# A change to a kernel

A Trainium2 kernel in Tile. Each change is traced through the code before it is run; then its result is given, and at the end why.

## The inputs

From the reference program:

~~~python
kernel_name = 'mk_gps_d1_gnn_r8_efc6e2'
~~~

The reference program's inputs, by name, type and shape:

~~~text
x: float32 [12500, 256]
src: int32 [200000]
dst: int32 [200000]
L0_gnn_Wl0: float32 [256, 256]
L0_gnn_bl0: float32 [256]
L0_gnn_Wr0: float32 [256, 256]
L0_gnn_Wl1: float32 [256, 256]
L0_gnn_bl1: float32 [256]
L0_gnn_Wr1: float32 [256, 256]
L0_gnn_Wl2: float32 [256, 256]
L0_gnn_bl2: float32 [256]
L0_gnn_Wr2: float32 [256, 256]
L0_mix_W_qkv: float32 [256, 384]
L0_mix_W_out: float32 [128, 256]
L0_mix_b_out: float32 [256]
L0_ffn_router_w: float32 [8, 256]
L0_ffn_w1: float32 [8, 256, 256]
L0_ffn_b1: float32 [8, 256]
L0_ffn_w2: float32 [8, 256, 256]
L0_ffn_b2: float32 [8, 256]
~~~

## The kernel

This version passes the check below. Parts that the changes do not touch are left out, as marked.

~~~python
import math
import struct
from collections import deque
from contextlib import ExitStack
import concourse.bass as bass
import concourse.tile as tile
from concourse import mybir
from concourse._compat import with_exitstack
F32 = mybir.dt.float32
BF = mybir.dt.bfloat16
I32 = mybir.dt.int32
U16 = mybir.dt.uint16
U32 = mybir.dt.uint32
AF = mybir.ActivationFunctionType
OP = mybir.AluOpType
AX = mybir.AxisListType
DVE = mybir.EngineType.DVE
PE = mybir.EngineType.PE
SYNC = mybir.DependencyInfo(mybir.DependencyClass.Sync, mybir.DependencyReason.DATA)
PSUM = bass.MemoryType.PSUM
DRAM = bass.MemoryType.DRAM
P = 128
D = 256
HEADS = 4
HD = 32
NE = 8
EPS = 1e-5
SLOPE = 0.01
G = 4
RING, SHARED = (4, 6, 4), (1, 2, 2)
W = D + 1
AHEAD = 8
EARLY = 16
MSGS, PARTED = 32, 24
FEW = 4
HOTS = 3
BACK = 4
PAIRS = 3
LAST = 1
DENSE = 2 * PAIRS
SPAN = 3
TILES = 2
REST = 2
SHARE = (1.1, 0.95, 1.12)
@with_exitstack
def gps_kernel(ctx: ExitStack, tc: tile.TileContext, x, src, dst, wlr, bl, wq, wk, wv,
               w_out, b_out, rw, w1, b1, w2, b2, out):
    nc = tc.nc
    N = x.shape[0]
    E = src.shape[0]
    NB = (N + P - 1) // P
    tail = N - (NB - 1) * P
    EP = max(p for p in range(1, P + 1) if E % p == 0)
    EC = E // EP
    NCH = max(c for c in range(1, 6) if EC % c == 0)
    CW = EC // NCH
    NS = (E + NB * (P - 1)) // P
    FEWER = NB - DENSE
    MORE = NB - 2 * LAST
    falling, group_of = [], []
    SMALL = FEWER - 4
    for r0, r1, most in ((0, SMALL, G), (SMALL, NB, 2)):
        for r in range(r0, r1, most):
            n = min(most, r1 - r)
            group_of.extend([len(falling)] * n)
            falling.append((NB - r - n, n))
    NG = len(falling)
    NC = (NS + P - 1) // P
    FAR = 1 << 21
    def ends_by(r, sign=1):
        p = 1 - math.sqrt((NB - r) * P / (NB * P)) if r < NB else 1.0
        spread = math.sqrt(E * p * (1 - p)) / P
        return int(E * p / P + r / 2 + sign * (4.5 * math.hypot(spread, math.sqrt(r / 12)) + 2))
    due = [min((ends_by(r + 1) + FEW - 1) // FEW * FEW, NS) for r in range(NB)]
    NBIN = (NB + SPAN - 1) // SPAN
    PARTS = P // NBIN
    RUNS = (P + PARTS - 1) // PARTS
    ROWS = PARTS * NBIN
    def stretch(k):
        def first(b):
            p = math.sqrt(b * P / (NB * P))
            return E * p, 4.5 * math.sqrt(E * p * (1 - p))
# ... lines 83 to 94 left out
    def word(hi):
        return struct.unpack("<f", struct.pack("<I", hi << 16))[0]
    SRC0, NONE = 0x1000, 0x0800
    consts = ctx.enter_context(tc.tile_pool(name="consts", bufs=1))
    dram = ctx.enter_context(tc.tile_pool(name="dram", bufs=1, space=DRAM))
    edges = dram.tile([E + P, 2], I32, name="edges")
    y_tab = [dram.tile([NB * P, D], F32, name=f"y{i}") for i in range(3)]
    y_parts = dram.tile([NB * P, 3 * D], BF, name="y_parts")
    z_tab = [dram.tile([NB * P, D], F32, name=f"z{i}") for i in range(3)]
    xT_tab = dram.tile([P, 2, NB * P], F32, name="xT_tab")
    xa_tab = dram.tile([NB * P, D], F32, name="xa_tab")
    counts = [dram.tile([NB * P, 2 * P], F32, name=f"counts{k}") for k in range(PAIRS)]
    by_source = [dram.tile([PARTS * RUNS * ((w + 7) // 8 * 8 + run), 1], F32, name=f"by_source{k}")
                 for k, (_, w, run, _) in enumerate(stretches)]
    run_at = [dram.tile([P, NBIN], I32, name=f"run_at{k}") for k in range(PAIRS)]
    def rows(t, b, n):
        return t[b * P:(b + n) * P, :].rearrange("(j p) d -> p j d", p=P)
    def load_x(t, b, n):
        if b + n < NB or tail == P:
            nc.sync.dma_start(t[:, :n, :], rows(x, b, n))
            return
        nc.vector.memset(t, 0.0)
        if n > 1:
            nc.sync.dma_start(t[:, :n - 1, :], rows(x, b, n - 1))
        nc.sync.dma_start(t[:tail, n - 1, :], x[N - tail:N, :])
    def spread(t):
        return bass.AP(tensor=t.tensor, offset=t.offset,
                       ap=[[0, P], [D, t.shape[0]], [1, D]])
    diff = consts.tile([P, P], I32, name="diff")
    nc.gpsimd.iota(diff, pattern=[[1, P]], base=0, channel_multiplier=-1)
    ident = consts.tile([P, P], F32, name="ident")
    nc.vector.tensor_scalar(ident, diff, 0.0, None, op0=OP.is_equal)
    cols = consts.tile([P, P], F32, name="cols")
    nc.gpsimd.iota(cols, pattern=[[1, P]], base=0, channel_multiplier=0,
                   allow_small_or_imprecise_dtypes=True)
    ones = consts.tile([P, P], F32, name="ones")
    nc.vector.memset(ones, 1.0)
    due_sb = consts.tile([1, NB], F32, name="due_sb")
    for r in range(NB):
        nc.gpsimd.memset(due_sb[:, r:r + 1], float(due[r]))
    eps = consts.tile([P, 1], F32, name="eps")
    nc.vector.memset(eps, EPS)
    bl_sb = consts.tile([P, 3, D], F32, name="bl_sb")
    bo_sb = consts.tile([P, 1, D], F32, name="bo_sb")
    m2_sb = consts.tile([P, 2, D], F32, name="m2_sb")
    wlr_sb = consts.tile([P, 3, 2, 2 * D], F32, name="wlr_sb")
    wq_sb = consts.tile([P, 2, HEADS * HD], F32, name="wq_sb")
    wk_sb = consts.tile([P, 2, HEADS * HD], F32, name="wk_sb")
    wv_sb = consts.tile([P, 2, HEADS * HD], F32, name="wv_sb")
    wo_sb = consts.tile([P, D], F32, name="wo_sb")
    slot_stack = ctx.enter_context(ExitStack())
    slotp = slot_stack.enter_context(tc.tile_pool(name="slotp", bufs=1, side="right"))
    words = [slotp.tile([P, (w + 7) // 8 * 8], F32, name=f"words{k}")
             for k, (_, w, _, _) in enumerate(stretches)]
    where = slotp.tile([1, NS], I32, name="where")
    other = slotp.tile([1, 1], I32, name="other")
    src_of = slotp.tile([P, NC * P], I32, name="src_of")
    dst_of = slotp.tile([P, NC * P], F32, name="dst_of")
    def norm_stats(pool, t, n):
        st = pool.tile([P, G, nc.vector.BN_STATS_DIM], F32, name="st")
        mv = pool.tile([P, G, nc.vector.BN_AGGR_DIM], F32, name="mv")
        for j in range(n):
            nc.vector.bn_stats(st[:, j, :], t[:, j, :])
            nc.vector.bn_aggr(mv[:, j, :], st[:, j, :])
        rs = pool.tile([P, G], F32, name="rs")
        nc.scalar.activation(rs[:, :n], mv[:, :n, 1], AF.Sqrt, bias=eps)
        return mv, rs
    def normed(o, t, mv, rs, n):
        nc.vector.reciprocal(rs[:, :n], rs[:, :n])
        for j in range(n):
            nc.vector.tensor_scalar(o[:, j, :], t[:, j, :], mv[:, j, 0:1], rs[:, j:j + 1],
                                    op0=OP.subtract, op1=OP.mult)
    def linear(psum, bufs, pool, layer, w, hT, b, n, parts=None):
        for j0 in range(0, n, 2):
            ps = []
            for j in range(j0, min(j0 + 2, n)):
                p = psum.tile([P, 2 * D], F32, name="p_mm", tag="p_mm", bufs=bufs)
                for k in range(2):
                    nc.tensor.matmul(p, hT[:, k, j * P:(j + 1) * P], w[:, k, :],
                                     start=(k == 0), stop=(k == 1))
                ps.append(p)
            yz = pool.tile([P, 2, 2 * D], F32, name="yz", tag="t_b")
            m = len(ps)
            if parts:
                y3 = parts.tile([P, 2, 3, D], BF, name="y3", bufs=2)
                whole_y = parts.tile([P, 2, D], F32, name="whole_y", bufs=2)
# ... lines 181 to 197 left out
    with ExitStack() as first:
        sort = first.enter_context(tc.tile_pool(name="sort", bufs=1))
        work = first.enter_context(tc.tile_pool(name="work", bufs=2))
        psum = first.enter_context(tc.tile_pool(name="psum1", bufs=1, space=PSUM))
        def first_norm(b, n):
            xt = work.tile([P, G, D], F32, name="xt", bufs=8)
            load_x(xt, b, n)
            o = work.tile([P, G, D], F32, name="o_norm", bufs=3)
            mv, rs = norm_stats(work, xt, n)
            nc.vector.reciprocal(rs[:, :n], rs[:, :n])
            less = work.tile([P, G], F32, name="less_mean")
            nc.vector.scalar_tensor_tensor(less[:, :n], mv[:, :n, 0], -1.0, rs[:, :n],
                                           op0=OP.mult, op1=OP.mult)
            for j in range(n):
                nc.scalar.activation(o[:, j, :], xt[:, j, :], AF.Identity, bias=less[:, j:j + 1],
                                     scale=rs[:, j:j + 1])
            nc.scalar.dma_start(rows(y_tab[0], b, n), o[:, :n, :])
        blk = sort.tile([EP, EC], BF, name="blk")
        val = sort.tile([EP, EC, 2], I32, name="val")
        def blocks_of(o, t, lo):
            nc.vector.tensor_scalar(lo, t, P - 1, None, op0=OP.bitwise_and)
            nc.vector.tensor_scalar(t, t, 7, None, op0=OP.logical_shift_right)
            nc.vector.tensor_scalar(o, t, float(NB), None, op0=OP.min)
            nc.vector.scalar_tensor_tensor(t, o, float(P), lo, op0=OP.mult, op1=OP.add)
        for c in range(NCH):
            s = slice(c * CW, (c + 1) * CW)
            dst_i = work.tile([EP, CW], I32, name="dst_i", tag="t0")
            nc.sync.dma_start(dst_i, dst.rearrange("(p c) -> p c", p=EP)[:, s])
            src_i = work.tile([EP, CW], I32, name="src_i", tag="t1")
            nc.scalar.dma_start(src_i, src.rearrange("(p c) -> p c", p=EP)[:, s])
            lo = work.tile([EP, CW], I32, name="lo", tag="t2", bufs=1)
# ... lines 229 to 231 left out
        fill = sort.tile([P, 2], I32, name="fill")
# ... lines 233 to 237 left out
        nxt_i = sort.tile([EP, 1], I32, name="nxt_i")
        nc.vector.memset(nxt_i, FAR)
        nc.sync.dma_start(nxt_i[:EP - 1], dst.rearrange("(p c) -> p c", p=EP)[1:, 0:1])
        nxt = sort.tile([EP, 1], BF, name="nxt")
        nxt_lo = sort.tile([EP, 1], I32, name="nxt_lo")
        blocks_of(nxt, nxt_i, nxt_lo)
        falls = sort.tile([EP, NCH + 1], F32, name="falls")
        for c in range(NCH):
            s = slice(c * CW, min((c + 1) * CW, EC - 1))
            less = work.tile([EP, CW], BF, name="less", tag="eq")
# ... lines 248 to 251 left out
        fall = sort.tile([EP, 1], F32, name="fall")
        nc.vector.tensor_reduce(fall, falls, AX.X, OP.max)
        p_fall = psum.tile([1, 1], F32, name="p_fall", tag="p_sm")
        nc.tensor.matmul(p_fall, fall, ones[:EP, 0:1], start=True, stop=True)
        fall_i = sort.tile([1, 1], I32, name="fall_i")
# ... lines 257 to 259 left out
        def place_all():
            n_of = sort.tile([EP, NCH, NB + 1], F32, name="n_of")
            for c in range(NCH):
                for b in range(NB + 1):
                    eq = work.tile([EP, CW], BF, name="eq0", tag="eq")
# ... lines 265 to 267 left out
            n_all = sort.tile([EP, NB + 1], F32, name="n_all")
# ... lines 269 to 272 left out
            upper = sort.tile([P, P], F32, name="upper")
            nc.vector.tensor_scalar(upper, diff, 0.0, None, op0=OP.is_gt)
            p_tot = psum.tile([P, NB + 1], F32, name="p_tot", tag="p_sm")
            nc.tensor.matmul(p_tot, ones[:EP, :], n_all, start=True, stop=True)
            ends = sort.tile([EP, NB + 1], F32, name="ends_e")
            nc.vector.tensor_tensor_scan(ends, ones[:EP, :NB + 1], p_tot[:EP], 0.0,
                                         op0=OP.mult, op1=OP.add)
            base = [sort.tile([EP, NB + 1], F32, name=f"base{c}") for c in range(NCH)]
            nc.vector.tensor_sub(base[0], ends, p_tot[:EP])
            nc.vector.tensor_scalar(base[0], base[0], -1.0, None, op0=OP.add)
            p_ear = psum.tile([P, NB + 1], F32, name="p_ear", tag="p_sm")
# ... lines 284 to 287 left out
            ones_w = sort.tile([EP, CW], U16, name="ones_w")
            nc.vector.memset(ones_w, 1)
            for c in range(NCH):
                s = slice(c * CW, (c + 1) * CW)
                pos = work.tile([EP, CW], F32, name="pos", tag="t0")
                nc.vector.memset(pos, 0.0)
                for b in range(NB + 1):
                    eq = work.tile([EP, CW], U16, name="eq", tag="eq")
                    nc.vector.tensor_scalar(eq, blk[:, s], float(b), None, op0=OP.is_equal)
                    run = work.tile([EP, CW], F32, name="run", tag="t1")
# ... lines 298 to 300 left out
                at = work.tile([EP, CW], I32, name="at", tag="t2", bufs=1)
# ... lines 302 to 319 left out
        NK = (E + P - 1) // P
        first_of = sort.tile([P, 1], F32, name="first_of")
        nc.gpsimd.iota(first_of, pattern=[[0, 1]], base=0, channel_multiplier=P,
                       allow_small_or_imprecise_dtypes=True)
        first_r = sort.tile([P, NB + 1], F32, name="first_r")
        nc.gpsimd.iota(first_r, pattern=[[P, NB + 1]], base=0, channel_multiplier=0,
                       allow_small_or_imprecise_dtypes=True)
        KC = (NK + P - 1) // P
        samp_i = sort.tile([P, KC], I32, name="samp_i")
# ... lines 329 to 334 left out
        samp = sort.tile([P, KC], F32, name="samp")
        nc.vector.tensor_copy(samp, samp_i)
        p_lt = psum.tile([P, 1], F32, name="p_lt", tag="p_sm")
        for c in range(KC):
            past = work.tile([P, NB + 1], F32, name="past_s", tag="past_c")
# ... lines 340 to 342 left out
        row0 = sort.tile([NB + 1, 1], F32, name="row0")
        nc.vector.tensor_scalar(row0, p_lt[:NB + 1], -1.0, 0.0, op0=OP.add, op1=OP.max)
        nc.vector.tensor_scalar(row0, row0, float(P), None, op0=OP.mult)
        row_i = sort.tile([NB + 1, 1], I32, name="row_i")
        nc.vector.tensor_copy(row_i, row0)
        near = sort.tile([NB + 1, P, 2], I32, name="near")
# ... lines 349 to 351 left out
        start_c = sort.tile([P, 1], F32, name="start_c")
        nc.vector.memset(start_c, 0.0)
        near_lt = sort.tile([NB + 1, P], F32, name="near_lt")
# ... lines 355 to 357 left out
        turn_i = sort.tile([P, NB + 1], I32, name="turn_i")
        nc.gpsimd.iota(turn_i, pattern=[[1, NB + 1]], base=-NB, channel_multiplier=1)
        turn = sort.tile([P, NB + 1], F32, name="turn")
        nc.vector.tensor_scalar(turn, turn_i, 0.0, None, op0=OP.is_equal)
        p_st = psum.tile([P, NB + 1], F32, name="p_st", tag="p_sm")
        nc.tensor.matmul(p_st, start_c.to_broadcast([P, P]), turn, start=True, stop=True)
        starts = sort.tile([P, NB + 1], F32, name="starts")
        nc.vector.tensor_copy(starts, p_st)
        n_i = sort.tile([P, NB], I32, name="n_i")
# ... lines 367 to 369 left out
        slots = sort.tile([P, NB], F32, name="slots")
        nc.vector.tensor_copy(slots, n_i)
        ends = sort.tile([P, NB], F32, name="ends")
        nc.vector.tensor_tensor_scan(ends, ones[:, :NB], slots, 0.0, op0=OP.mult, op1=OP.add)
        shift = sort.tile([P, NB], F32, name="shift")
# ... lines 375 to 377 left out
        step = sort.tile([P, NB], F32, name="step")
        nc.vector.memset(step[:, NB - 1:], float(FAR))
        nc.vector.tensor_sub(step[:, :NB - 1], shift[:, 1:], shift[:, :NB - 1])
        p_en = psum.tile([P, P], F32, name="p_en", tag="p_sm")
        nc.tensor.transpose(p_en[:NB, :], ends, ident)
        end_c = sort.tile([NB, 1], F32, name="end_c")
        nc.vector.tensor_copy(end_c, p_en[:NB, 0:1])
        for s0 in range(0, NS, 512):
            n = min(512, NS - s0)
            nums = work.tile([NB, 512], F32, name="nums", bufs=1)
            nc.gpsimd.iota(nums, pattern=[[1, 512]], base=s0, channel_multiplier=0,
                           allow_small_or_imprecise_dtypes=True)
            past = work.tile([NB, 512], F32, name="past", bufs=1)
            nc.vector.tensor_scalar(past, nums, end_c, None, op0=OP.is_ge)
            p_blk = psum.tile([1, 512], F32, name="p_blk", tag="p_sm")
# ... lines 393 to 395 left out
        number = sort.tile([P, 1], F32, name="number")
        nc.gpsimd.iota(number, pattern=[[0, 1]], base=0, channel_multiplier=1,
                       allow_small_or_imprecise_dtypes=True)
        chunk = sort.tile([P, PARTS], F32, name="chunk")
# ... lines 400 to 403 left out
        col_no = sort.tile([P, max(w for _, w, _, _ in stretches)], F32, name="col_no")
        nc.gpsimd.iota(col_no, pattern=[[1, col_no.shape[1]]], base=0, channel_multiplier=0,
                       allow_small_or_imprecise_dtypes=True)
        def pack(k, flags):
            lo, w, run, held = stretches[k]
            pair = work.tile([P, w, 2], I32, name="pair", tag="t0")
            nc.sync.dma_start(pair, edges[lo:lo + P * w, :].rearrange("(p c) t -> p c t", p=P))
            is_k = work.tile([P, w], I32, name="is_k", tag="t1")
# ... lines 412 to 423 left out
            from_ = work.tile([P, NBIN + 1], F32, name="from_")
            nc.vector.memset(from_, 0.0)
            for g in range(NBIN):
                junk = work.tile([P, words[k].shape[1]], BF, name="junk", tag="eq")
                nc.vector.tensor_scalar(junk, words[k], word(SRC0 + g * SPAN * P), None,
                                        op0=OP.is_ge, op1=OP.add, accum_out=from_[:, g:g + 1])
            long = work.tile([P, NBIN], F32, name="long")
            nc.vector.tensor_sub(long, from_[:, :NBIN], from_[:, 1:])
            p_row = psum.tile([P, P], F32, name="p_row", tag="p_sm")
            nc.tensor.matmul(p_row[:PARTS, :NBIN], chunk, long, start=True, stop=True)
            row = work.tile([PARTS, NBIN], F32, name="row")
            nc.vector.tensor_scalar(row, p_row[:PARTS, :NBIN], float(held), None, op0=OP.is_gt)
            nc.vector.tensor_scalar(long, long, float(run), None, op0=OP.is_gt)
            p_bad = psum.tile([1, P], F32, name="p_bad", tag="p_sm")
# ... lines 438 to 444 left out
            at = work.tile([P, NBIN], I32, name="run_at")
# ... lines 446 to 449 left out
        late = sort.tile([1, 2 * NB + PAIRS * (NBIN + 2)], F32, name="late")
# ... lines 451 to 458 left out
        any_late = sort.tile([1, 1], F32, name="any_late")
        nc.vector.tensor_reduce(any_late, late, AX.X, OP.max)
        nc.vector.tensor_copy(other, any_late)
        slot_no = sort.tile([P, NC], F32, name="slot_no")
        nc.gpsimd.iota(slot_no, pattern=[[P, NC]], base=0, channel_multiplier=1,
                       allow_small_or_imprecise_dtypes=True)
        for c in range(NC):
            past = work.tile([P, NB], F32, name="past_c")
            nc.vector.tensor_scalar(past, ends, slot_no[:, c:c + 1], None, op0=OP.is_le)
            of = work.tile([P, 2], F32, name="of")
# ... lines 469 to 475 left out
            of_i = work.tile([P, 1], I32, name="of_i")
# ... lines 477 to 479 left out
            got = work.tile([P, P, 2], I32, name="got")
# ... lines 481 to 483 left out
            got_f = work.tile([P, 2, P], F32, name="got_f")
# ... lines 485 to 487 left out
            for t, to in ((0, src_of), (1, dst_of)):
                p_t = psum.tile([P, P], F32, name="p_t", tag="p_mm", bufs=5)
# ... lines 490 to 493 left out
    def slot(layer, s, at, to_of, msgs, work, psum):
        w = W if layer == 0 else D
        msg = msgs[s % len(msgs)]
        nc.gpsimd.indirect_dma_start(
            out=msg[:, :D], out_offset=None, in_=y_tab[layer],
            in_offset=bass.IndirectOffsetOnAxis(ap=src_of[:, s:s + 1], axis=0))
        hot = work.tile([P, P], F32, name="hot", bufs=6)
        nc.vector.tensor_scalar(hot, cols, dst_of[:, s:s + 1], None, op0=OP.is_equal)
        p = psum.tile([P, W], F32, name="p_agg", bufs=2)
        nc.tensor.matmul(p[:, :w], hot, msg[:, :w], start=True, stop=True)
        to = to_of[:, bass.ds(at, w)]
        nc.vector.tensor_add(to, to, p[:, :w])
    def addresses(table, s, n, held, engine, pitch):
        _, at = nc.values_load_multi_w_load_instructions(
            table[0:1, s:min(s + AHEAD, n)], engines=[engine], min_val=0,
            max_val=(held - 1) * pitch, skip_runtime_bounds_check_because="clamped above")
        return at
    def finish(layer, b, n, sums, inv, work, h):
        r0 = NB - b - n
        if layer == 0:
            nc.vector.tensor_scalar(inv[:, r0:r0 + n], sums[:, :n, D], 1.0, None, op0=OP.max)
            nc.vector.reciprocal(inv[:, r0:r0 + n], inv[:, r0:r0 + n])
            m = work.tile([P, G, D], F32, name="mean", tag="t_a")
# ... lines 517 to 534 left out
    def turned(t, n, work, psum, tag, banks=("p_tr", "p_sm"), rests=1):
        tT = work.tile([P, 2, G * P], F32, name="turned", tag=tag)
        ps = []
        for k in range(2):
            p_tr = psum.tile([P, G * P], F32, name="p_tr", tag=banks[k], bufs=1)
# ... lines 540 to 547 left out
    def products(layer, b, n, m, h, work, psum, parts=None):
        if layer == 0:
            mT = yield from turned(m, n, work, psum, "t_b")
            for j0 in range(0, n, 2):
                nj = min(2, n - j0)
                p = psum.tile([P, 2, D], F32, name="p_l", tag="p_mm", bufs=2)
# ... lines 554 to 564 left out
    class Attention:
        def __init__(self, pool):
            self.top = pool.tile([P, 1], F32, name="top")
            self.ctx = pool.tile([P, P + 1], F32, name="ctx_sum")
            self.value = [pool.tile([P, G, P + 1], F32, name=f"value{i}") for i in range(2)]
            self.turn = 0
            nc.vector.memset(self.top, -1e30)
            nc.vector.memset(self.ctx, 0.0)
            for v in self.value:
                nc.vector.memset(v[:, :, P:], 1.0)
    def first_products(b, n, work, psum):
        xn = work.tile([P, G, D], F32, name="xn", tag="t_d")
# ... lines 577 to 580 left out
        z = work.tile([P, G, D], F32, name="z0", tag="t_a")
        for j0 in range(0, n, 2):
            nj = min(2, n - j0)
            p = psum.tile([P, 2, D], F32, name="p_z", tag="p_mm", bufs=2)
# ... lines 585 to 592 left out
    def keys_and_values(b, n, a, work, psum):
        valid = min(N - b * P, n * P)
        xT = work.tile([P, 2, G * P], F32, name="xT0", tag="t_c")
        nc.sync.dma_start(xT[:, :, :n * P], xT_tab[:, :, b * P:(b + n) * P])
        yield 0.0
        p_k = psum.tile([P, G * P], F32, name="p_k", tag="p_mm", bufs=2)
# ... lines 599 to 601 left out
        new = work.tile([P, 3], F32, name="new")
# ... lines 603 to 605 left out
        eT = work.tile([P, G * P], F32, name="eT", bufs=1)
# ... lines 607 to 613 left out
        p_v = psum.tile([P, G, P], F32, name="p_v", tag="p_mm", bufs=2)
# ... lines 615 to 621 left out
        p_e = psum.tile([P, G * P], F32, name="p_e", tag="p_tr", bufs=1)
        for j in range(n):
            nc.tensor.transpose(p_e[:, j * P:(j + 1) * P], eT[:, j * P:(j + 1) * P], ident)
        en = work.tile([P, G * P], F32, name="en", bufs=1)
# ... lines 626 to 628 left out
        p_ctx = psum.tile([P, P + 1], F32, name="p_ctx", tag="p_sm", bufs=1)
# ... lines 630 to 635 left out
    def context(a, work, psum):
        yield 0.0
        rsum = work.tile([P, 1], F32, name="rsum")
        nc.vector.reciprocal(rsum, a.ctx[:, P:])
        ctx_bd = work.tile([P, P], F32, name="ctx_bd", tag="cx", bufs=3)
# ... lines 641 to 646 left out
        p_ct = psum.tile([P, P], F32, name="p_ct", tag="p_sm", bufs=1)
        nc.tensor.transpose(p_ct, ctx_bd, ident)
        ctx_t = work.tile([P, P], F32, name="ctx_t", tag="cx", bufs=3)
# ... lines 650 to 652 left out
        p_cw = psum.tile([P, D], F32, name="p_cw", tag="p_sm", bufs=1)
        nc.tensor.matmul(p_cw, ctx_t, wo_sb, start=True, stop=True)
        cw = work.tile([P, D], F32, name="cw", tag="eT", bufs=1)
# ... lines 656 to 658 left out
        for k in range(2):
            p_q = psum.tile([P, P], F32, name="p_q", tag="p_sm", bufs=1)
            nc.tensor.transpose(p_q, wq_sb[:, k, :], ident)
            wqT = work.tile([P, P], F32, name="wqT", tag="cx", bufs=3)
# ... lines 663 to 665 left out
            p_m = psum.tile([P, D], F32, name="p_m", tag="p_sm", bufs=1)
# ... lines 667 to 670 left out
    def attended(b, n, work, psum):
        xT = work.tile([P, 2, G * P], F32, name="xT1", tag="t_c")
        nc.sync.dma_start(xT[:, :, :n * P], xT_tab[:, :, b * P:(b + n) * P])
        xa = work.tile([P, G, D], F32, name="xa", tag="t_a")
# ... lines 675 to 677 left out
        for j0 in range(0, n, 2):
            nj = min(2, n - j0)
            p = psum.tile([P, 2, D], F32, name="p_a", tag="p_mm", bufs=2)
# ... lines 681 to 687 left out
    def softmaxed(b, n, e):
        work, psum = e.work, e.psum
        xt = work.tile([P, G, D], F32, name="x3", tag="t_a")
        nc.sync.dma_start(xt[:, :n, :], rows(xa_tab, b, n))
        o = work.tile([P, G, D], F32, name="o3", tag="t_d")
# ... lines 693 to 696 left out
        low = work.tile([P, G], F32, name="low")
        nc.vector.tensor_reduce(low[:, :n], o[:, :n, :], AX.X, OP.max, negate=True)
        yield 0.0
        tot = work.tile([P, G], F32, name="tot")
        for j in range(n):
            ex = work.tile([P, D], F32, name="ex", bufs=1)
# ... lines 703 to 720 left out
        p_r = psum.tile([P, G, NE], F32, name="p_r", tag="p_sm", bufs=1)
# ... lines 722 to 726 left out
        lg = work.tile([P, G, NE], F32, name="lg")
        nc.vector.tensor_copy(lg[:, :n], p_r[:, :n])
        mx = work.tile([P, G, 1], F32, name="mx")
# ... lines 730 to 734 left out
        v8 = work.tile([P, G, NE], F32, name="v8")
        i8 = work.tile([P, G, NE], U32, name="i8")
# ... lines 737 to 740 left out
        i8f = work.tile([P, G, NE], F32, name="i8f")
        nc.vector.tensor_copy(i8f[:, :n], i8[:, :n])
        den = work.tile([P, G, 1], F32, name="den")
# ... lines 744 to 747 left out
        comb = work.tile([P, G, NE], F32, name="comb")
        pick = work.tile([P, G, NE], F32, name="pick")
        nums = cols[:, :NE].rearrange("p (o e) -> p o e", o=1)
# ... lines 751 to 758 left out
        p_c = psum.tile([G * NE, P], F32, name="p_c", tag="p_sm", bufs=1)
        nc.tensor.transpose(p_c[:n * NE], comb[:, :n].rearrange("p j e -> p (j e)"), ident)
        yield 0.3
        combT = work.tile([G * NE, P], F32, name="combT")
        nc.scalar.copy(combT[:n * NE], p_c[:n * NE])
        yield 0.0
        for j0 in range(0, n, 2):
            nj = min(2, n - j0)
            p_b = psum.tile([P, 2, D], F32, name="p_b", tag="p_sm", bufs=1)
# ... lines 768 to 775 left out
    def store(b, n, xt):
        if b + n < NB or tail == P:
            nc.sync.dma_start(rows(out, b, n), xt[:, :n, :])
        else:
            if n > 1:
                nc.sync.dma_start(rows(out, b, n - 1), xt[:, :n - 1, :])
            nc.sync.dma_start(out[N - tail:N, :], xt[:tail, n - 1, :])
    def expert_steps(e):
        work, psum = e.work, e.psum
        before, late, head, stored = [], [], None, None
        def go_on():
            nonlocal head
            if head is None and e.ready and not e.made and not stored:
                head = softmaxed(*e.ready.popleft(), e)
            if head is None:
                return -1.0
            cost = next(head, None)
            if cost is None:
                head = None
                return 0.0
            return cost
        def weigh():
            while late:
                p, xt, comb, i, j0, m = late.pop(0)
                for j in range(j0, j0 + m):
                    nc.vector.scalar_tensor_tensor(xt[:, j, :], p[:, j - j0, :], comb[:, j, i:i + 1],
                                                   xt[:, j, :], op0=OP.mult, op1=OP.add)
        def outer(half):
            cost = 0.0
            if before:
                hT, b, n, xt, comb, i = before[0]
                j0, m = 2 * half, min(2, n - 2 * half)
                if m > 0:
                    p = psum.tile([P, 2, D], F32, name="p_y", bufs=2)
# ... lines 810 to 818 left out
        while True:
# ... lines 820 to 836 left out
            for i in range(NE):
                hT = work.tile([P, 2, G * P], F32, name="hT3", tag="t_c")
                for m in range(2):
                    p_h = psum.tile([P, G * P], F32, name="p_h", tag="p_mm", bufs=2)
# ... lines 841 to 862 left out
    class Experts:
        def __init__(self, big, work, psum):
            self.work, self.psum = work, psum
            self.ready, self.made, self.last = deque(), deque(), False
            self.w1 = big.tile([P, NE, 2, D], F32, name="w1_sb")
            self.w2 = big.tile([P, NE, 2, D], F32, name="w2_sb")
            self.rw = big.tile([P, 2, NE], F32, name="rw_sb")
            nc.scalar.dma_start(self.rw, rw)
            self.b1 = big.tile([P, NE, 2], F32, name="b1_sb")
            nc.scalar.dma_start(self.b1, b1)
            self.b2 = big.tile([G * NE, G, D], F32, name="b2_sb")
# ... lines 874 to 879 left out
    def open_pool(stack, name, **kw):
        return stack.enter_context(tc.tile_pool(name=name, **{"bufs": 1, **kw}))
    def take_messages(lists, n):
        msgs = [lists.tile([P, W], F32, name=f"msg{i}") for i in range(n)]
        for msg in msgs:
            nc.vector.memset(msg[:, D:], 1.0)
        return msgs
    def run(steps):
        for _ in steps:
            pass
    def one_by_one():
        with ExitStack() as stack:
            aggp = open_pool(stack, "agg")
            agg = aggp.tile([P, NB * W], F32, name="agg")
            aggv = agg.rearrange("p (b w) -> p b w", w=W)
            inv = aggp.tile([P, NB], F32, name="inv")
            nc.vector.memset(agg, 0.0)
            nc.vector.tensor_scalar(where, where, float(W), None, op0=OP.mult)
            with ExitStack() as inner:
# ... lines 899 to 903 left out
                for layer in range(3):
# ... lines 905 to 912 left out
                    for b, n in falling:
# ... lines 914 to 918 left out
                        h = work.tile([P, G, D], F32, name="h")
# ... lines 920 to 929 left out
    def on_the_way():
        with ExitStack() as stack:
            lists = open_pool(stack, "lists_w")
            work = open_pool(stack, "work_w", bufs=2)
            inv = lists.tile([P, NB], F32, name="inv_w")
            tables = [where, lists.tile([1, NS], I32, name="where1")]
# ... lines 936 to 952 left out
            msgs = [parted.tile([P, 3 * D], BF, name=f"msg_parts{i}") for i in range(PARTED)]
# ... lines 954 to 960 left out
    class Counts:
        def __init__(self, stack):
            self.making, self.work = stack.enter_context(ExitStack()), None
            self.stack, self.tables, self.stored, self.sorting = stack, {}, 0, True
        def sorted_by_source(self, k):
# ... lines 966 to 968 left out
            blank = pool.tile([P, w8 + run], F32, name="blank", tag="c")
# ... lines 970 to 972 left out
            idx = pool.tile([P, RUNS], I32, name="idx", bufs=PAIRS)
# ... lines 974 to 980 left out
            sorted_ = pool.tile([P, w8 + run], F32, name="sorted")
# ... lines 982 to 989 left out
            run_no = pool.tile([P, n], U16, name="run_no")
            nc.gpsimd.iota(run_no, pattern=[[1, RUNS], [0, run]], base=0, channel_multiplier=0)
            got = pool.tile([P, n], F32, name="got_runs")
# ... lines 993 to 1000 left out
            new = pool.tile([P, n], F32, name="new_hi", tag="a")
# ... lines 1002 to 1012 left out
            packed = pool.tile([P, segs * P], F32, name="packed")
            if held < segs * P:
                nc.vector.memset(packed[:, held:], word(NONE))
            for r in range(0, held, 8):
# ... lines 1017 to 1020 left out
                if n > 4 * w8:
                    yield
            halves = packed.bitcast(U16).rearrange("p (c h) -> p c h", h=2)
            tabs = []
            for h, shift, zero, name in ((1, 6, SRC0 >> 6, "source"), (0, 8, 0, "target")):
                whole_no = pool.tile([P, segs * P], U16, name="whole_no", tag="c")
# ... lines 1027 to 1029 left out
                as_f = pool.tile([P, segs * P], F32, name="as_f", tag="a")
                nc.vector.tensor_scalar(as_f[:ROWS], whole_no[:ROWS], -float(zero), None, op0=OP.add)
                yield
                p_t = self.psum.tile([P, 4 * P], F32, name="p_t")
                for i in range(segs):
                    nc.tensor.transpose(p_t[:, i * ROWS:(i + 1) * ROWS],
                                        as_f[:ROWS, i * P:(i + 1) * P], ident[:ROWS, :ROWS])
                tab = pool.tile([P, segs * ROWS], F32, name=f"{name}_of", bufs=2)
                nc.scalar.copy(tab, p_t[:, :segs * ROWS])
                tabs.append(tab)
                yield
            is_one = pool.tile([P, segs * ROWS], BF, name="is_one", bufs=2)
            nc.vector.tensor_scalar(is_one, tabs[0], 0.0, None, op0=OP.is_ge)
            self.tables[k] = *tabs, is_one
            yield
        def counted(self, k, whole, inv):
            source, target, is_one = self.tables.pop(k)
            self.sorting = False
            segs, half = source.shape[1] // ROWS, k % 2 * 2 * P
            hots = {}
            def make(g):
                src_hot = self.pool.tile([P, 9, SPAN * P], BF, name="src_hot", bufs=2)
                dst_hot = self.pool.tile([P, 9, 2 * P], BF, name="dst_hot", bufs=2)
                hots[g] = []
                for i in range(segs * PARTS):
                    c = i // PARTS * ROWS + i % PARTS * NBIN + g
                    nc.vector.tensor_scalar(src_hot[:, i, :], self.nums, source[:, c:c + 1], None,
                                            op0=OP.is_equal)
                    nc.vector.tensor_scalar(dst_hot[:, i, :], self.nums[:, :2 * P],
                                            target[:, c:c + 1], None, op0=OP.is_equal)
                    hots[g].append((src_hot[:, i, :], dst_hot[:, i, :], is_one[:, c:c + 1]))
                    if i % 3 == 2:
                        yield
            yield from make(0)
            for g in range(NBIN):
                if g + 1 < NBIN:
                    yield from make(g + 1)
                n = min(SPAN, NB - g * SPAN)
                sb = self.pool.tile([P, SPAN, 2 * P], F32, name="counts_sb")
                mine = hots.pop(g)
                for t0 in range(0, n, 2):
                    m = min(2, n - t0)
                    p = self.psum.tile([P, 2, 2 * P], F32, name="p_n")
# ... lines 1073 to 1076 left out
                    if t0 == 0:
                        for _, d_hot, one in mine:
                            nc.tensor.matmul(whole[0:1, half:half + 2 * P], one, d_hot,
                                             start=False, stop=True, skip_group_check=True)
                    nc.scalar.copy(sb[:, t0:t0 + m, :], p[:, :m, :])
                    yield
                nc.sync.dma_start(rows(counts[k], g * SPAN, n), sb[:, :n, :])
            row = self.pool.tile([1, 2 * P], F32, name="row", tag="counts_sb")
            nc.scalar.copy(row, whole[0:1, half:half + 2 * P])
            yield
            yield
            p_t = self.psum.tile([P, 2], F32, name="p_t")
            for q in range(2):
                nc.tensor.transpose(p_t[:, 1 - q:2 - q], row[:, q * P:(q + 1) * P],
                                    ident[0:1, 0:1])
            yield
            mine = inv[:, NB - 2 * k - 2:NB - 2 * k]
            nc.vector.tensor_scalar(mine, p_t, 1.0, None, op0=OP.max)
            nc.vector.reciprocal(mine, mine)
            nc.vector.memset(whole[0:1, half:half + 2 * P], 0.0)
            yield
        def all_counted(self, psum, whole, inv):
            self.psum, self.pool = psum, open_pool(self.making, "counting")
            nc.vector.memset(whole, 0.0)
            self.nums = self.pool.tile([P, SPAN * P], U16, name="nums")
            nc.gpsimd.iota(self.nums, pattern=[[1, SPAN * P]], base=0, channel_multiplier=0)
            self.least = self.pool.tile([P, 1], F32, name="least")
            nc.gpsimd.iota(self.least, pattern=[[0, 1]], base=0, channel_multiplier=1,
                           allow_small_or_imprecise_dtypes=True)
            self.less = self.pool.tile([P, 1], F32, name="less")
            for c in range(PARTS - 1, 0, -1):
                nc.vector.tensor_scalar(self.less, self.least, float(c * NBIN), float(-NBIN),
                                        op0=OP.is_ge, op1=OP.mult)
                if c == PARTS - 1:
                    total = self.pool.tile([P, 1], F32, name="total")
                    nc.vector.tensor_copy(total, self.less)
                else:
                    nc.vector.tensor_add(total, total, self.less)
            nc.vector.tensor_add(self.least, self.least, total)
            nc.vector.tensor_scalar(self.least, self.least, float(SPAN * P), float(SRC0),
                                    op0=OP.mult, op1=OP.add)
            nc.vector.tensor_scalar(self.less, self.least, -64.0, float(SRC0 - NONE),
                                    op0=OP.mult, op1=OP.add)
            for _ in range(16):
                yield
            def all_sorted():
                pairs = [self.sorted_by_source(k) for k in range(PAIRS)]
                for k, steps in enumerate(pairs):
                    while self.stored == k:
                        next(steps)
                        yield
                for _ in range(MSGS - FEW):
                    yield
                for k, steps in enumerate(pairs):
                    for _ in range(MSGS if k else 0):
                        yield
                    yield from steps
            sorting, k, counting = all_sorted(), 0, None
            while k < PAIRS:
                next(sorting, None)
                if counting is None and k in self.tables:
                    counting = self.counted(k, whole, inv)
                if counting and next(counting, 0) == 0:
                    k, counting = k + 1, None
                yield
            self.making.close()
        def sums(self, layer, acc, take_up, pairs=PAIRS, tiles=TILES, bufs=4):
            n_t, loaded = (NB + tiles - 1) // tiles, deque()
            jobs = [(k, t) for k in range(pairs) for t in range(n_t)]
            def load(k, t):
                n = min(tiles, NB - t * tiles)
                c = self.work.tile([P, tiles, 2 * P], F32, name="count", bufs=bufs)
                nc.sync.dma_start(c[:, :n, :], rows(counts[k], t * tiles, n))
                y = self.work.tile([P, tiles, D], F32, name="y_c", bufs=bufs)
                nc.sync.dma_start(y[:, :n, :], rows(y_tab[layer], t * tiles, n))
                loaded.append((c, y, n))
# ... lines 1153 to 1155 left out
            for i, (k, t) in enumerate(jobs):
# ... lines 1157 to 1159 left out
                for j in range(n):
                    for h in range(2):
                        nc.tensor.matmul(acc[:, h * D:(h + 1) * D], c[:, j, h * P:(h + 1) * P],
                                         y[:, j, :], start=False, stop=True,
                                         skip_group_check=True)
                    yield
                if t == n_t - 1:
                    for _ in range(2):
                        yield
                    for h in range(2):
                        take_up(NB - 1 - 2 * k - h, acc[:, h * D:(h + 1) * D])
                    for _ in range(4):
                        yield
    class OneTag:
        def __init__(self, pool, bufs):
            self.pool, self.bufs = pool, bufs
        def tile(self, shape, dtype, name, tag=None, bufs=None):
            return self.pool.tile(shape, dtype, name=name, tag="any", bufs=self.bufs)
    def on_the_way_of(layer, table, last, work, psum, inv, msgs, a, c, e):
# ... lines 1179 to 1181 left out
        acc = psum.tile([P, ring * pitch], F32, name="acc")
        products_at, evicts = f"products{layer}", f"evicts{layer}"
        hots, made_of, cleared, taken, zs, at, at_of = {}, {}, {}, {}, {}, (), -1
        rows_of = {}
        now, soon, later, made, left = [None, None], deque(), deque(), set(), {}
        whole = psum.tile([P, 2 * D], F32, name="whole", tag="whole")
        if layer == 0:
            psum = OneTag(psum, 3)
        def sums_of(r):
            return acc[:, (r % ring) * pitch:(r % ring) * pitch + w]
        def make_hots(s):
            n = min(FEW, last - s)
            hot = (e.parted if e else work).tile([P, FEW, P], BF if e else F32, name="hots",
                                                 bufs=HOTS + 1)
            for i in range(n):
                hots[s + i] = hot[:, i, :]
            if not e:
                for i in range(n):
                    nc.scalar.activation(hot[:, i, :], cols, AF.Abs, bias=dst_of[:, s + i:s + i + 1],
                                         scale=-1.0)
                nc.scalar.activation(hot[:, :n, :], hot[:, :n, :], AF.Relu, bias=ones[:, 0:1],
                                     scale=-1.0)
                return
            nc.vector.tensor_tensor(
                hot[:, :n, :], cols.rearrange("p (o c) -> p o c", o=1).to_broadcast([P, n, P]),
                dst_of[:, s:s + n].rearrange("p (n o) -> p n o", o=1).to_broadcast([P, n, P]),
                OP.is_equal)
        def gather(s):
            got = nc.gpsimd.indirect_dma_start(
                out=msgs[s % held] if e else msgs[s % held][:, :D], out_offset=None,
                in_=y_parts if e else y_tab[layer],
                in_offset=bass.IndirectOffsetOnAxis(ap=src_of[:, s:s + 1], axis=0))
            rows_of[s] = got.ins
            if s >= held:
                last_reader = [made_of[s - held + FEW - 1]] if s % FEW == 0 else []
                for ins in last_reader:
                    tc.add_manual_dep(got.ins, ins.name, SYNC, reason="reads the messages before")
                tc.declare_no_dep(got.ins, group=products_at, keep=last_reader,
                                  reason="behind that of the first of these slots")
        def product(s):
            nonlocal at, at_of
# ... lines 1223 to 1226 left out
            for k in range(3 if e else 1):
# ... lines 1228 to 1232 left out
                for ins in ready:
                    tc.add_manual_dep(got.ins, ins.name, SYNC,
# ... lines 1235 to 1239 left out
        def take_up(r, sums=None):
# ... lines 1241 to 1246 left out
            if layer == 0:
                if g not in taken:
                    taken[g] = (work.tile([P, G, D], F32, name="mean") if by_slots else
                                c.work.tile([P, G, D], F32, name="mean_c"))
# ... lines 1251 to 1278 left out
        def load_z(g):
            b, n = falling[g]
            if g >= group_of[FEWER] and not e:
                zs[g] = c.work.tile([P, 2, D], F32, name="h_c", bufs=PAIRS)
            else:
                zs[g] = work.tile([P, G, D], F32, name="h", bufs=3)
            nc.sync.dma_start(zs[g][:, :n, :], rows(z_tab[layer], b, n))
        def ask(g):
            while layer == 0 and g not in made:
                stage(1)
            load_z(g)
# ... lines 1290 to 1309 left out
        def step():
            cost = next(experts, -1.0)
            return None if cost < 0 else max(cost, 0.35)
# ... lines 1313 to 1317 left out
        elif layer == 1:
            later.extend([-1, keys_and_values(b, n, a, work, psum), False] for b, n in falling)
            later.append([-1, context(a, work, psum), False])
            later.extend([g, attended(b, n, work, psum), False]
                         for g, (b, n) in enumerate(falling))
# ... lines 1323 to 1325 left out
        z_by = [max((when[NB - b - 1] if layer == 0 else due[NB - b - n]) - 16, 0)
                for b, n in falling if NB - b <= blocks]
        counting, summing = None, None
        n_steps = (LAST if e else PAIRS) * (NB + 6) + 3
        if layer == 0:
            counting = c.all_counted(psum, whole, inv)
        sums_to = last - (100 if e else 40)
        due_steps, done_steps = 0.0, 0
        credit, r, g = 0.0, 0, 0
        nc.vector.memset(acc, 0.0)
        if e:
            nc.vector.memset(whole, 0.0)
            summing, pace = c.sums(layer, whole, take_up, LAST, 1, 2), n_steps / sums_to
        for s in range(0, HOTS * FEW, FEW):
            make_hots(s)
# ... lines 1341 to 1424 left out
    def halves(w):
        return np.ascontiguousarray(np.swapaxes(w.reshape(2, P, *w.shape[1:]), 0, 1))
# ... lines 1427 to 1447 left out
def kernel(**inputs):
    import concourse.bacc as bacc
    from concourse.bass_utils import run_bass_kernel_spmd
    arrays = arrange(inputs)
    nc = bacc.Bacc("TRN2", target_bir_lowering=False, num_devices=1)
    args = [nc.dram_tensor(f"in_{k}", v.shape, mybir.dt.from_np(v.dtype), kind="ExternalInput").ap()
            for k, v in arrays.items()]
    out = nc.dram_tensor("out", arrays["x"].shape, F32, kind="ExternalOutput").ap()
    with tile.TileContext(nc) as tc:
        gps_kernel(tc, *args, out)
    r = run_bass_kernel_spmd(nc, [{f"in_{k}": v for k, v in arrays.items()}], core_ids=[0])
    return r.results[0]["out"]
~~~

## The check

Each version is built for the chip and then run in the instruction-level simulator with its race detector on. The run must end, and the outputs must be finite and agree with the reference within bounds. A version can fail by a data race, a semaphore race, a deadlock, NaN or inf, wrong values, a read of memory that it has not written, or a refusal by the build. The simulator fills memory that was never written with NaN and refuses most reads of bytes that still belong to an earlier tile. Tile gives a tile its slot at its first write; tiles of one tag take their slots in the order in which the code first writes them, while other ready work may be reordered; a deadlock over slots is found when the kernel is built. The race detector takes semaphore waits and drains, with what follows from them, as order. Queue order serves between TensorE's matmuls and transposes, except in the row-tile case below; on another engine it does not order a compute instruction's write after an earlier compute instruction's read, whatever the distance. It also counts as data races, when nothing orders them, two engines on one PSUM bank and 32-partition quadrant, reads included; two matmuls from different row tiles of one tiling mode into one bank and quadrant; and two Pool instructions in which different Q7 cores both read or both write the same 16 partitions, the cores being counted from each operand's start partition. A wait on an engine's compute instruction covers its earlier compute instructions. Most reads of SBUF or PSUM bytes last written under another tensor's name are refused, padding included.

## Change 1, to the kernel above

~~~diff
--- before.py
+++ after.py
@@ -10,6 +10,7 @@
 BF = mybir.dt.bfloat16
 I32 = mybir.dt.int32
 U16 = mybir.dt.uint16
+HALF = mybir.dt.float16
 U32 = mybir.dt.uint32
 AF = mybir.ActivationFunctionType
 OP = mybir.AluOpType
@@ -1053,10 +1054,11 @@
                 hots[g] = []
                 for i in range(segs * PARTS):
                     c = i // PARTS * ROWS + i % PARTS * NBIN + g
-                    nc.vector.tensor_scalar(src_hot[:, i, :], self.nums, source[:, c:c + 1], None,
-                                            op0=OP.is_equal)
-                    nc.vector.tensor_scalar(dst_hot[:, i, :], self.nums[:, :2 * P],
-                                            target[:, c:c + 1], None, op0=OP.is_equal)
+                    self.beside(nc.vector.tensor_scalar(
+                        src_hot[:, i, :], self.nums, source[:, c:c + 1], None, op0=OP.is_equal))
+                    self.beside(nc.vector.tensor_scalar(
+                        dst_hot[:, i, :], self.nums[:, :2 * P], target[:, c:c + 1], None,
+                        op0=OP.is_equal))
                     hots[g].append((src_hot[:, i, :], dst_hot[:, i, :], is_one[:, c:c + 1]))
                     if i % 3 == 2:
                         yield
@@ -1095,11 +1097,15 @@
             nc.vector.reciprocal(mine, mine)
             nc.vector.memset(whole[0:1, half:half + 2 * P], 0.0)
             yield
-        def all_counted(self, psum, whole, inv):
+        def all_counted(self, psum, whole, inv, spare, beside):
             self.psum, self.pool = psum, open_pool(self.making, "counting")
             nc.vector.memset(whole, 0.0)
-            self.nums = self.pool.tile([P, SPAN * P], U16, name="nums")
-            nc.gpsimd.iota(self.nums, pattern=[[1, SPAN * P]], base=0, channel_multiplier=0)
+            count_up = self.pool.tile([P, SPAN * P], U16, name="count_up", tag="c")
+            nc.gpsimd.iota(count_up, pattern=[[1, SPAN * P]], base=0, channel_multiplier=0)
+            nums = self.pool.tile([P, SPAN * P], HALF, name="nums")
+            nc.vector.tensor_copy(nums, count_up)
+            nc.vector.tensor_copy(spare[:, :SPAN * P // 2], nums.bitcast(F32))
+            self.nums, self.beside = spare.bitcast(HALF)[:, :SPAN * P], beside
             self.least = self.pool.tile([P, 1], F32, name="least")
             nc.gpsimd.iota(self.least, pattern=[[0, 1]], base=0, channel_multiplier=1,
                            allow_small_or_imprecise_dtypes=True)
@@ -1189,6 +1195,10 @@
             psum = OneTag(psum, 3)
         def sums_of(r):
             return acc[:, (r % ring) * pitch:(r % ring) * pitch + w]
+        def beside(got):
+            tc.declare_no_dep(got.ins, group=products_at, keep=[],
+                              reason="no sums lie in these columns")
+            tc.add_to_no_dep_group(evicts, got.ins)
         def make_hots(s):
             n = min(FEW, last - s)
             hot = (e.parted if e else work).tile([P, FEW, P], BF if e else F32, name="hots",
@@ -1328,7 +1338,7 @@
         counting, summing = None, None
         n_steps = (LAST if e else PAIRS) * (NB + 6) + 3
         if layer == 0:
-            counting = c.all_counted(psum, whole, inv)
+            counting = c.all_counted(psum, whole, inv, acc[:, W + 3:2 * D], beside)
         sums_to = last - (100 if e else 40)
         due_steps, done_steps = 0.0, 0
         credit, r, g = 0.0, 0, 0
~~~

### Trace

1. The hunks in order.
 - A new name `HALF` for float16.
 - In `make`, the two `tensor_scalar` compares per chunk are wrapped in `self.beside(...)`. Their input is still `self.nums`.
 - `all_counted` takes `spare` and `beside`. It makes `count_up` (U16, 384 wide, tag `"c"`) and `nums` (fp16, 384 wide), copies `nums.bitcast(F32)` (192 words) into `spare`, and sets `self.nums` to an fp16 view of `spare`.
 - A new `beside` declares no dependency of the instruction on the group `products_at`, with `keep=[]`, and puts it into the group `evicts`.
 - The call now passes `acc[:, W + 3:2 * D]`, a PSUM slice of `acc`.

2. Shape of the slice. W = 257, so the slice is columns 260 to 511, 252 fp32 words. The view `[:, :SPAN * P]` is 384 halves = 192 words, columns 260 to 451, so it stays in bounds. Its byte start inside `acc` is 1040, a multiple of 4. The copy into it is an fp32 copy of fp32, a 4-byte write, which PSUM takes from VectorE. No narrow PSUM write occurs.

3. Are the copied values intact? Word k holds fp16(2k) in the low half and fp16(2k+1) in the high half. For k = 0 this is 0x3C000000; for k = 191 the high half is fp16(383) = 0x5DFC. The exponent never becomes all ones, and no word is subnormal, so the fp32 move keeps the bits. Integers to 383 are exact in fp16. Values close here.

4. Is the compare legal? Its tensor input is fp16 in PSUM at an element-aligned address; the Trainium skill's PSUM page lets VectorE read any dtype there. The scalar `source[:, c:c + 1]` is an fp32 column in SBUF, and the output is BF in SBUF. There is one PSUM tensor input. Nothing to refuse.

5. Is `spare` overwritten or unwritten when read? `counting = c.all_counted(...)` only creates the generator; its body runs at the first `next`. `nc.vector.memset(acc, 0.0)` stands after the call and before the slot loop, so unless a left-out line advances the generator first, the zeroing precedes the copy in code order. Both touch `acc` and neither goes through `beside`, so the tracker orders them. `sums_of(r)` covers `(r % ring) * pitch` with width w, and with w = 257 row 0 takes columns 0 to 256, clear of 260. The lines that set `ring`, `pitch` and `w` are left out, as are the clearing lines in `take_up`.

6. What is the tag `"c"` effect? `count_up` is written by the iota, read by one copy, and later `blank` and `whole_no` use the same tag. There is no later reader of `count_up`, so the slot is free for them after that copy. `nums` has its own slot and shrinks nothing of note: 768 bytes, as before. No deadlock shows.

7. Which bank does the view share? Columns 260 to 451 are bytes 1040 to 1807 of the first 2 KiB of `acc`, that is, its first bank. `sums_of(0)` starts at column 0 of `acc`, in that same bank, whatever the left-out `pitch` is. A 257-word matmul output must lie in one bank, and `RING[0]` is 4 with `SHARED[0]` 1, so four banks with one row each is the consistent reading: 4 + `whole` + `OneTag(psum, 3)` = 8 banks. Thus rows r = 0, 4, 8, ... accumulate in the bank that holds `self.nums`, over all 128 partitions, all four quadrants.

8. Does anything order a compare against the products of such a row? `tc.declare_no_dep(got.ins, group=products_at, keep=[], ...)` removes every dependency of the compare on the product matmuls, and keeps none. `tc.add_to_no_dep_group(evicts, got.ins)` puts the compare among the evictions. How `product` uses that group is left out, but its name and this use suggest that products skip that group too. The first call alone already frees a compare from waiting for earlier products. The stated reason, "no sums lie in these columns", is about bytes. The PSUM page says the guard must be by bank × quadrant: a TensorE write and a VectorE read there collide even on disjoint columns.

9. Could another wait order them by accident? Run it in time.
 - At the first slots, the generator sets up, spends 16 yields, and then sorts, so no compare is issued yet.
 - Middle: pair 0's `counted` starts once `self.tables[0]` exists, after at least the `MSGS - FEW` = 28 further yields. From then, `make(g)` issues three chunks of two compares per yield, while the slot loop goes on issuing products with `acc` addresses loaded at run time.
 - Last: the same goes on for `PAIRS` = 3 pairs of `NBIN` groups each.

 A compare's remaining waits include those on its `source`/`target` tables, on the free slot of `src_hot`/`dst_hot` (readers: the count matmuls) and on the `spare` write. The slot wait can make VectorE observe some TensorE progress: products issued before the count matmul waited for are thereby behind it. Products issued after that matmul are not. An eviction on VectorE would likewise cover only the products of the rows it takes up, while row r + 4 then fills the same bank. So there remain products of rows with r % 4 = 0 that neither precede nor wait for the neighbouring compares.

10. Does it matter that the compare only reads? No: the check counts two engines on one PSUM bank and quadrant, reads included. Before the change `self.nums` was an SBUF tile and the compares never touched PSUM, so this pairing is new. The `beside` calls cover only the compares; the initial copy keeps its tracked order.

11. Remaining places. `whole` is a separate tile, so its matmuls and row read do not change. `nums` widths in `make` (`:2 * P` = 256 halves) stay inside 384.

12. Weighing. Values, alignment, space, tags and first writes hold on the printed lines. The fault is in step 8: layer 0 lets VectorE read a bank into which TensorE writes every fourth row, with the ordering removed. It needs no particular schedule, since the detector looks for missing order, and many slots offer the pair. The forecast is a data race of the PSUM bank kind. The left-out `product` and pitch lines leave a little doubt.

Verdict before the run: it fails with a data race (chance of passing: 8 in 100).

### Result

The version failed with a data race.

~~~text
PsumBankConflict: PSUM bank conflict (core 0): DVE READ(acc_73347) and the earlier PE WRITE(acc_73347) both use PSUM bank 0, partitions 0-31, and nothing orders them: the earlier instruction is PE instruction #981 and engine DVE is only synchronized with PE instructions through #978.
Prior Instruction I-77502 :  PE Matmult out=[dt.float32@acc_73347_set:R[PE_tmp_175241][[2048, 128], [1, 257]]] in=[dt.float32@msg17_73297_set:[[257, 128], [1, 257]], dt.float32@hots_77369_set+128:[[512, 128], [1, 128]]] start_tensor_calc=False stop_tensor_calc=True tile_size=(128, 128) tile_position=(0, 0) 
Current Instruction I-77514 : DVE TensorScalarPtr out=[dt.bfloat16@src_hot_77512_set:[[3456, 128], [1, 384]]] in=[dt.float16@acc_73347_set+520:[[4096, 128], [1, 384]], dt.float32@source_of_77459_set:[[297, 128], [1, 1]]] op0=AluOpType.is_equal reverse0=False op1=AluOpType.bypass reverse1=False apply_transpose=False is_tensor_scalar_addr=False is_scalar_tensor_tensor=False is_tensor_tensor_scan=False negate_second_output=False  update:S[DVE_49]+=2
~~~

## Trying a fix

Step 8 found this, and step 9 the missing wait: DVE I-77514 reads `acc_73347` in bank 0 while PE #981, the `msg17` product I-77502, writes there; DVE's waits reach only #978. Both `beside` declarations must go, so that tracking orders either direction.

~~~diff
--- before.py
+++ after.py
@@ -1055,9 +1055,9 @@
                 for i in range(segs * PARTS):
                     c = i // PARTS * ROWS + i % PARTS * NBIN + g
-                    self.beside(nc.vector.tensor_scalar(
-                        src_hot[:, i, :], self.nums, source[:, c:c + 1], None, op0=OP.is_equal))
-                    self.beside(nc.vector.tensor_scalar(
+                    nc.vector.tensor_scalar(
+                        src_hot[:, i, :], self.nums, source[:, c:c + 1], None, op0=OP.is_equal)
+                    nc.vector.tensor_scalar(
                         dst_hot[:, i, :], self.nums[:, :2 * P], target[:, c:c + 1], None,
-                        op0=OP.is_equal))
+                        op0=OP.is_equal)
                     hots[g].append((src_hot[:, i, :], dst_hot[:, i, :], is_one[:, c:c + 1]))
                     if i % 3 == 2:
@@ -1098,5 +1098,5 @@
             nc.vector.memset(whole[0:1, half:half + 2 * P], 0.0)
             yield
-        def all_counted(self, psum, whole, inv, spare, beside):
+        def all_counted(self, psum, whole, inv, spare):
             self.psum, self.pool = psum, open_pool(self.making, "counting")
             nc.vector.memset(whole, 0.0)
@@ -1106,5 +1106,5 @@
             nc.vector.tensor_copy(nums, count_up)
             nc.vector.tensor_copy(spare[:, :SPAN * P // 2], nums.bitcast(F32))
-            self.nums, self.beside = spare.bitcast(HALF)[:, :SPAN * P], beside
+            self.nums = spare.bitcast(HALF)[:, :SPAN * P]
             self.least = self.pool.tile([P, 1], F32, name="least")
             nc.gpsimd.iota(self.least, pattern=[[0, 1]], base=0, channel_multiplier=1,
@@ -1196,8 +1196,4 @@
         def sums_of(r):
             return acc[:, (r % ring) * pitch:(r % ring) * pitch + w]
-        def beside(got):
-            tc.declare_no_dep(got.ins, group=products_at, keep=[],
-                              reason="no sums lie in these columns")
-            tc.add_to_no_dep_group(evicts, got.ins)
         def make_hots(s):
             n = min(FEW, last - s)
@@ -1339,5 +1335,5 @@
         n_steps = (LAST if e else PAIRS) * (NB + 6) + 3
         if layer == 0:
-            counting = c.all_counted(psum, whole, inv, acc[:, W + 3:2 * D], beside)
+            counting = c.all_counted(psum, whole, inv, acc[:, W + 3:2 * D])
         sums_to = last - (100 if e else 40)
         due_steps, done_steps = 0.0, 0
~~~

Without the declarations a compare waits for earlier products in its bank, and a later product, likely freed only from the group `evicts`, waits for earlier compares. The numbers stay in PSUM columns 260 to 451. Pools and slots are unchanged, and the added edges follow code order, so they likely close no cycle. The left-out handling in `product` and `take_up` is the remaining risk: an undeclared compare might still escape one of its orders. Chance of passing: 83 in 100.

The patched version passed the check.

The run confirms that the unwaived version passes the simulator; it was not run on a chip. The patch cures the fault: compares still read PSUM, but their overlap with products is given up, likely with products in other banks too, as those addresses are register-held. "must go" is too strong: reading the SBUF tile `nums` would also mend it. The forecast's group `evicts` was a guess at left-out lines.

## Why change 1 failed

The deciding rule, in the check and the Trainium skill's PSUM page, is per bank and 32-partition quadrant, reads included; disjoint columns are no ground for a waiver.

On a chip, by that page, such overlap raises `PSUM_COLLISION` and mostly gives the colliding read wrong data, so a run can be harmed when the accesses overlap in time.

The trace in hindsight. Steps 7 and 8 decided it, and both hold. Step 9 is too narrow where it says that an eviction covers only the products of the rows it takes up: a wait on an engine's compute instruction covers its earlier compute instructions too, but still not the later products.

Step 7 inferred the ring layout because the pitch lines are left out. The message's `acc` partition step of 4096 halves is 2048 fp32 words, four banks, which supports that reading. Step 9 argued that slot waits cover only earlier products; the message agrees that VectorE's waits fell short of this product, though it does not say which instruction made them.

How `product` uses `evicts` stayed unseen and was not needed for the verdict, since the reported pair is an earlier product and a later compare. Step 8 does need the products to belong to `products_at`; the lines that would put them there are left out too, but `gather` waives the same group, and the missing wait in the message agrees with it. The patched version also needs later products to wait for earlier compares; its pass agrees with that, though those lines stay unseen.

To carry over. When dependencies between two engines on a PSUM tile are waived because their columns are disjoint, check the waiver against bank and 32-partition quadrant, reads included.
